# A change to a kernel

A Trainium2 kernel in raw Bass. Each change is traced through the code before it is run; then its result is given, and at the end why.

## The inputs

The reference program's inputs, by name, type and shape:

~~~text
x: float32 [6250, 256]
src: int32 [206250]
dst: int32 [206250]
edge_weight: float32 [206250]
L0_gnn_W: float32 [2, 256, 256]
L0_gnn_bias: float32 [256]
L0_ffn_gate_w: float32 [256, 16]
L0_ffn_gate_b: float32 [16]
L0_ffn_w1: float32 [16, 256, 512]
L0_ffn_b1: float32 [16, 512]
L0_ffn_w2: float32 [16, 512, 256]
L0_ffn_b2: float32 [16, 256]
L0_ffn_gamma: float32 [256]
L0_ffn_beta: float32 [256]
~~~

## The kernel

This version passes the check below. Parts that the changes do not touch are left out, as marked.

~~~python
from contextlib import ExitStack
import concourse.bass as bass
from concourse import mybir
ALU = mybir.AluOpType
ACT = mybir.ActivationFunctionType
AX_X = mybir.AxisListType.X
F32 = mybir.dt.float32
I32 = mybir.dt.int32
U32 = mybir.dt.uint32
P = 128
N = 6250
D = 256
DH = D // P
NE = 206250
EPS = 1e-5
W = -(-N // P)
LASTR = N - (W - 1) * P
NP = W * P
# ... lines 19 to 24 left out
TWIN = 60
SUB = 17
FIRST_SUB = 6
CB = 3
# ... lines 29 to 44 left out
    return sum(len(subs_of(k)) for k in range(c))
def puts_through(c, n):
    return sum(chunk_cols(k) for k in range(c % n, c + 1, n))
# ... lines 48 to 62 left out
LG = 7
LGS = W // LG
assert LG * LGS == W
PAIRS = -(-W // 2)
# ... lines 67 to 73 left out
def windows_of(a):
    return [v for v in (2 * a, 2 * a + 1) if v < W]
# ... lines 76 to 80 left out
    after = []
# ... lines 82 to 100 left out
SLOTS = 8
PIECE = 7
ORDER = [a for k in range(PAIRS // 2) for a in (PAIRS - 1 - k, k)] + [PAIRS // 2]
# ... lines 104 to 106 left out
X = 16
F = 512
FH = F // P
CAP = -(-N // P) * P + P
STEPS = (2 * N + X * (P - 1) + X) // P
SPARE = STEPS - -(-2 * N // P)
NSLOT = X * CAP + SPARE * P
ROW = D + 2
XR = 8
TG = 4
FILLS = X + SPARE
# ... lines 118 to 127 stand in the diff
        return
    eng.wait_ge(sem, value)
def wait_apart(eng, always, sem, value):
# ... lines 131 to 133 left out
    wait(eng, sem, value)
def tok_shape(i):
    v = windows_of(ORDER[i])
    return (LASTR if v[-1] == W - 1 else P), len(v)
def column_blocks(a, s0, s1):
    return [(v, range(max(s0, v), s1)) for v in windows_of(a)]
def last_blocks(a):
# ... lines 141 to 146 stand in the diff
        def sb(name, shape, dt=F32):
            return ctx.enter_context(nc.sbuf_tensor(name, shape, dt))
        def bank(name):
            return ctx.enter_context(nc.psum_tensor(name, [P, 512], F32))
        def sem(name):
            return ctx.enter_context(nc.semaphore(name))
        def sems(name, n):
            return [sem(f"{name}{i}") for i in range(n)]
# ... lines 155 to 162 left out
        moe_out = dram("moe_out", (MROWS, D))
        RING = SLOTS * PIECE * P
        room = sb("room", [P, RING + 2 * W * D])
        G = sb("G", [P, W, D])
# ... lines 167 to 170 left out
        TOK_AT = W2_AT + X * FH * D
        def yz(s):
            return YZ[:, :, W - 1 - s, :]
        def parts(base):
            used = [base]
            def part(n):
                used[0] += n
                return room[:, used[0] - n:used[0]]
            return part
        part = parts(0)
# ... lines 181 to 186 left out
        diff_id = part(P)
        s_rowi = [part(P).bitcast(I32) for _ in range(2)]
        s_row = [part(P) for _ in range(2)]
        s_same = part(P)
        s_same_below = part(P)
        ln_mv = part(2 * W).rearrange("p (w k) -> p w k", k=2)
        ln_small = part(6 * W).rearrange("p (k w) -> p k w", k=6)
        pad_i = part(3 * PADS)[0:1, :].bitcast(I32)
        part = parts(TOK_AT)
# ... lines 196 to 201 stand in the diff
        b2_r = [part(D) for _ in range(XR)]
        xsT = [part(D).rearrange("p (k t) -> p k t", t=P) for _ in range(2)]
        hT = [part(F).rearrange("p (k t) -> p k t", t=P) for _ in range(2)]
        xb = [part(D) for _ in range(2)]
        ys = [part(D) for _ in range(4)]
        assert 4 * DH * F + XR * (ROW + D) + 2 * (D + F + D) + 4 * D <= W2_AT
        part = parts(0)
# ... lines 209 to 222 left out
        both = [tokens_sb(f"both{b}", 2) for b in range(2)]
        routed = [tokens_sb(f"routed{b}", 2) for b in range(2)]
        place = tokens_sb("place", 2)
# ... lines 226 to 235 stand in the diff
        beta_sb = used[:, 4 * P + D:4 * P + 2 * D]
        idx_tmp = sb("idx_tmp", [P, 3, LC], I32)
        spare_at = sb("spare_at", [P, 2, LC], I32)
        zeros = sb("zeros", [P, ZEROS])
        ident = sb("ident", [P, P])
        below = sb("below", [P, P])
# ... lines 242 to 248 stand in the diff
        need = sb("need", [1, W])
        bad = sb("bad", [P, 4])
        bad_sum = sb("bad_sum", [P, 1])
# ... lines 252 to 256 left out
        stats = sb("stats", [P, LG, 6])
        tok_mv = [sb(f"tok_mv{b}", [P, FG, 2]) for b in range(2)]
        tok_small = [sb(f"tok_small{b}", [P, 6, FG]) for b in range(2)]
# ... lines 260 to 267 left out
        step_f = sb("step_f", [P, 4])
# ... lines 269 to 276 left out
        row_bank = [bank("row0"), bank("row1")]
# ... lines 278 to 298 left out
        x_in = sems("x_in", LGS)
# ... lines 300 to 307 left out
        ext_in = sems("ext_in", 3)
        deduped = sem("deduped")
        zeroed = sems("zeroed", ZS)
        put = sems("put", 4)
        a_in = sems("a_in", SLOTS)
# ... lines 313 to 316 left out
        slow_in = sems("slow_in", 5)
# ... lines 318 to 331 left out
        tok_scattered = sems("tok_scattered", 3)
        tok_copied = sem("tok_copied")
        tok_raised = sem("tok_raised")
        counted = sem("counted")
        tiles_ready = sem("tiles_ready")
        cumulated = sem("cumulated")
# ... lines 338 to 343 left out
        tails_blank = sems("tails_blank", X // TG)
        w2_in = sem("w2_in")
        xs_in = sems("xs_in", XR)
        b2_in = sems("b2_in", XR)
        w1_in = sems("w1_in", 4)
# ... lines 349 to 354 left out
        y_out = sems("y_out", 4)
        m_in = sems("m_in", FR)
        mixed = sem("mixed")
        var_known = sem("var_known")
        sd_known = sem("sd_known")
        mix_scaled = sem("mix_scaled")
# ... lines 361 to 366 stand in the diff
        def as_column(a):
            return a.rearrange("(p a) -> p a", a=1)
        def rows_of(a, first, n):
            return a[first * P:(first + n) * P, :].rearrange("(w p) d -> p w d", p=P)
        def over(t, offset, dims):
            return bass.AP(t.tensor, t.offset + offset, [list(t.ap[0])] + dims)
# ... lines 373 to 377 left out
        def load_ext(eng, c):
            e = ext[c % 3]
            n = chunk_cols(c) + 2 * TWIN
            wait(eng, deduped, subs_before(c - 2))
            if c in (0, CHUNKS - 1):
                eng.dma_start(e[:, :, 0:n], end_rows(ends0 if c == 0 else ends1, c)).then_inc(ext_in[c % 3], 48)
            else:
                for k, a in enumerate((src, dst, edge_weight)):
                    view = edge_rows(a, c)
                    target = e[:, k, 0:n].bitcast(F32) if k == 2 else e[:, k, 0:n]
                    eng.dma_start(target, view).then_inc(ext_in[c % 3], 16)
        def fill_window(eng, w, run=224):
            wait(eng, zeroed[w % ZS], 16 * (w // ZS))
            eng.dma_start(adj_w[w, :, 0:W * P].rearrange("p (a b) -> p a b", b=run),
                          over(zeros[:, :], 0, [[0, W * P // run], [1, run]])).then_inc(zeroed[w % ZS], 16)
        def blank_spare(eng):
            eng.dma_start(slot_in[X * CAP:NSLOT, :], blank[X * P:FILLS * P, :]).then_inc(spare_blank, 16)
# ... lines 395 to 403 left out
        def ring_count():
            used = [0]
# ... lines 406 to 410 left out
        def _(sp):
            for k, a in enumerate((src, dst, edge_weight)):
                target = ends0[k:k + 1, TWIN:END0]
                sp.dma_start(target.bitcast(F32) if k == 2 else target, as_row(a[0:REAL0])).then_inc(ends_copied, 16)
# ... lines 415 to 424 left out
            for target, row in ((bias_sb, gnn_bias), (gate_b_sb, gate_b)):
                sp.dma_start(target[:], as_row(row).partition_broadcast(P)).then_inc(params_in, 16)
            with nc.allow_non_contiguous_dma("one element per partition"):
                sp.dma_start(b1_sb[:].rearrange("p (e c) -> p e c", c=FH), b1.rearrange("e (c p) -> p e c", p=P)).then_inc(params_in, 16)
            for k, a in enumerate((src, dst, edge_weight)):
                target = ends1[k:k + 1, 0:REAL1]
# ... lines 431 to 463 left out
            def next_slot():
                i = take()
                wait(sp, a_used, i - SLOTS + 1)
# ... lines 467 to 476 left out
            for i, a in enumerate(ORDER):
# ... lines 478 to 480 left out
                if i == 1:
                    sp.wait_ge(a_used, W * (W // PIECE) + sum(len(jobs) for jobs in COLUMNS))
                    for target, row in ((gamma_sb, gamma), (beta_sb, beta)):
                        sp.dma_start(target, as_row(row).partition_broadcast(P)).then_inc(affine_in, 16)
# ... lines 485 to 496 left out
            for b in range(3):
                sp.wait_ge(tok_scattered[b], 16 * sum(2 * tok_shape(i)[1] for i in range(b, PAIRS, 3)))
            for s in range(STEPS):
# ... lines 500 to 505 left out
                x8 = s % XR
                wait(sp, y_out[s % 4], 16 * ((s - XR) // 4 + 1))
                sp.dma_start(xs[x8], slot_in[bass.ds(at, P), :]).then_inc(xs_in[x8], 16)
                sp.dma_start(b2_r[x8], b2[bass.ds(e, 1), :].partition_broadcast(P)).then_inc(b2_in[x8], 16)
                if s == 1:
                    load_w1(sp, s, e)
# ... lines 512 to 517 stand in the diff
                u = g % FR
                wait(sp, mixed, g - FR + 1)
                for k, y in enumerate((y_a, y_b)):
# ... lines 521 to 526 stand in the diff
        def _(pool):
            exact = True
            pool.iota(diff_id, [[-1, P]], base=0, channel_multiplier=1, allow_small_or_imprecise_dtypes=exact).then_inc(iotas, 1)
# ... lines 530 to 532 left out
            pool.iota(row_id[:], [[0, 1]], base=0, channel_multiplier=1, allow_small_or_imprecise_dtypes=exact).then_inc(iotas, 1)
            pool.iota(slot_base[:], [[CAP, X]], base=0, channel_multiplier=0, allow_small_or_imprecise_dtypes=exact).then_inc(iotas, 1)
            pool.iota(ids[:], [[1, W], [NP, 2]], base=0, channel_multiplier=W, allow_small_or_imprecise_dtypes=exact).then_inc(iotas, 1)
            pool.iota(fill_ids[:], [[P, FILLS]], base=2 * NP, channel_multiplier=1, allow_small_or_imprecise_dtypes=exact).then_inc(iotas, 1)
            pool.wait_ge(slow_known, 1)
            slow = pool.value_load(slow_i[0:1, 0:1], min_val=0, max_val=1)
            with pool.If(slow):
                for w in range(W - ZS, W):
                    pool.wait_ge(zeroed[w % ZS], 16 * (w // ZS + 1))
                with pool.Fori(0, NE // P + 1) as k:
                    wait_apart(pool, consts_ready, slow_put, k + 1)
                    pool.indirect_dma_start(adj[:, :], bass.IndirectOffsetOnAxis(ap=s_at[:, 0:1], axis=0),
                                            s_val[:, 0:1], None, compute_op=ALU.add).then_inc(slow_stored, 16)
# ... lines 546 to 572 left out
            for s in range(STEPS):
                u = s % 4
                pool.wait_ge(ys_kept, s + 1)
                pool.indirect_dma_start(moe_out[:, :], bass.IndirectOffsetOnAxis(ap=xs[s % XR][:, D:D + 1].bitcast(I32), axis=0),
                                        ys[u], None).then_inc(y_out[u], 16)
        @block.scalar
        def _(act):
# ... lines 580 to 589 left out
            for g in range(LGS):
                last = g == LGS - 1
# ... lines 592 to 600 left out
            def apply(w):
                act.wait_ge(ln_scaled, w // LG + 1)
                wait(act, xn_turned, w - 1)
                act.activation(xn[w % 2], G[:, w, :], ACT.Identity, scale=ln_small[:, 4, w:w + 1],
                               bias=ln_small[:, 5, w:w + 1]).then_inc(ln_applied, 1)
# ... lines 606 to 648 left out
            def tok_root(i):
                r, n = tok_shape(i)
                act.wait_ge(tok_var, i + 1)
                act.activation(tok_small[i % 2][0:r, 1, 0:n], tok_small[i % 2][0:r, 0, 0:n], ACT.Sqrt).then_inc(tok_sd, 1)
            def tok_norm(i):
                r, n = tok_shape(i)
                act.wait_ge(tok_scaled, i + 1)
                wait(act, tok_scattered[i % 3], 16 * sum(2 * tok_shape(k)[1] for k in range(i % 3, i, 3)))
                for k, signal in enumerate((tok_t, tok_copied)):
                    for m in range(n):
                        last = act.activation(tt[i % 3][0:r, m, k, 0:D], G[0:r, 2 * ORDER[i] + m, :], ACT.Identity,
                                              scale=tok_small[i % 2][0:r, 4, m:m + 1], bias=tok_small[i % 2][0:r, 5, m:m + 1])
                    last.then_inc(signal, 1)
# ... lines 662 to 665 left out
            def tok_keep_turned(i):
                r, n = tok_shape(i)
                act.wait_ge(t_turned, i + 1)
                wait(act, tok_gated, i - 1)
# ... lines 670 to 683 left out
            def keep_xs(s):
                act.wait_ge(xs_turned, s + 1)
                wait(act, up_done, s - 1)
                act.copy(xsT[s % 2], turn[:, 0:D].rearrange("p (k t) -> p k t", t=P)).then_inc(xs_kept, 1)
            def keep_h(s):
                e = expert_of(act, s)
                act.wait_ge(up_done, s + 1)
                wait(act, down_done, s - 1)
                for c in range(FH):
                    last = act.activation(hT[s % 2][:, c, :], row_bank[s % 2][:, c * P:(c + 1) * P], ACT.Relu,
                                          bias=b1_sb[:, bass.ds(e * FH + c, 1)])
                last.then_inc(h_kept, 1)
# ... lines 696 to 706 left out
            for s in range(STEPS):
                if s + 1 < STEPS:
                    keep_h(s + 1)
                if s + 2 < STEPS:
                    keep_xs(s + 2)
# ... lines 712 to 721 stand in the diff
                    act.dma_start(rows_of(out, i, n), o_t[g % FR][:, 0:n, :]).then_inc(stored[g % FR], 16)
# ... lines 723 to 731 stand in the diff
                last.then_inc(mix_used, 1)
                if g > 0:
                    mix_store(g - 1)
            mix_store(len(FGS) - 1)
        @block.vector
        def _(dve):
            pad3 = pad_i[:, :].rearrange("a (k n) -> a k n", k=3)
            for k, value in enumerate((PAD_SRC, PAD_DST, 0)):
# ... lines 740 to 743 left out
            dve.memset(zeros[:], 0.0).then_inc(fills, 1)
            dve.memset(G[:, W - 1, :], 0.0).then_inc(fills, 1)
            dve.memset(ones[:], 1.0)
# ... lines 747 to 754 stand in the diff
            def make_index(at, s, d, t0, t1, t2):
                dve.tensor_scalar(t0, s, P - 1, 13, ALU.bitwise_and, ALU.logical_shift_left)
                dve.tensor_scalar(t1, d, P - 1, None, ALU.bitwise_and)
# ... lines 758 to 798 left out
            def refine(small_, r, c0, c1):
                v, sd, a, t, s, z = (small_[0:r, k, c0:c1] for k in range(6))
                dve.drain()
                dve.tensor_tensor(t, a, a, ALU.mult)
                dve.drain()
                dve.tensor_tensor(t, t, v, ALU.mult)
                dve.drain()
                dve.tensor_scalar(t, t, -0.5, 1.5, ALU.mult, ALU.add)
                dve.drain()
                return dve.tensor_tensor(s, a, t, ALU.mult)
            def shift(small_, mv, r, c0, c1):
                dve.drain()
                return dve.scalar_tensor_tensor(out=small_[0:r, 5, c0:c1], in0=mv[0:r, c0:c1, 0], scalar=-1.0, in1=small_[0:r, 4, c0:c1],
                                                op0=ALU.mult, op1=ALU.mult)
            def ln_measure(g):
# ... lines 814 to 822 left out
                dve.tensor_scalar(ln_small[:, 0, cols], ln_mv[:, cols, 1], EPS, None, ALU.add).then_inc(ln_var, 1)
            def ln_scale(g):
# ... lines 825 to 827 left out
                shift(ln_small, ln_mv, P, g * LG, (g + 1) * LG).then_inc(ln_scaled, 1)
# ... lines 829 to 843 left out
            dve.tensor_reduce(bad_sum[:], bad[:], AX_X, ALU.add).then_inc(bad_ready, 1)
# ... lines 845 to 848 left out
            ln_measure(0)
            ln_measure(1)
            ln_scale(0)
            dedupe(1)
            ln_scale(1)
            dedupe(2)
            ln_measure(2)
            ln_measure(3)
            ln_scale(2)
            ln_scale(3)
            dedupe(3)
            ln_measure(4)
            ln_measure(5)
            ln_scale(4)
            ln_scale(5)
# ... lines 864 to 869 stand in the diff
                    for loaded in slow_in:
                        dve.wait_ge(loaded, 16 * k + 16)
                    for f, i in ((s_f[:, 0:1], s_src[:]), (s_f[:, 1:2], s_dst[:]), (s_row[0], s_rowi[0]), (s_row[1], s_rowi[1])):
                        dve.tensor_copy(f, i)
                    dve.drain()
                    dve.tensor_scalar(s_same, s_row[1], s_f[:, 1:2], None, ALU.is_equal)
                    dve.drain()
                    dve.scalar_tensor_tensor(out=s_same, in0=s_row[0], scalar=s_f[:, 0:1], in1=s_same, op0=ALU.is_equal, op1=ALU.mult)
# ... lines 878 to 901 left out
            def keep_row(w):
                dve.drain()
                dve.wait_ge(a_used, pieces(W // PIECE))
                dve.tensor_tensor(yz(w)[:, 0, :], row_bank[w % 2][:, D:2 * D], yz(w)[:, 0, :], ALU.add).then_inc(y_kept, 1)
                if w > 0:
                    dve.tensor_tensor(G[:, w, :], row_bank[w % 2][:, 0:D], G[:, w, :], ALU.add).then_inc(row_kept, 1)
                else:
                    dve.engine_nop().then_inc(row_kept, 1)
            def keep_column(q, a, n, count):
# ... lines 911 to 913 left out
                return dve.tensor_tensor(g_pair, col_bank[q % CB][:, 0:n * D].rearrange("p (n d) -> p n d", d=D), g_pair, ALU.add).then_inc(col_kept, 1)
# ... lines 915 to 928 left out
            def tok_measure(i, q):
# ... lines 930 to 935 left out
                for m in range(n):
                    dve.bn_aggr(tok_mv[i % 2][0:r, m, :], stats[0:r, m, :])
                dve.drain()
                wait(dve, tok_copied, i - 1)
                dve.tensor_scalar(tok_small[i % 2][0:r, 0, 0:n], tok_mv[i % 2][0:r, 0:n, 1], EPS, None, ALU.add).then_inc(tok_var, 1)
                dve.wait_ge(tok_sd, i + 1)
                dve.reciprocal(tok_small[i % 2][0:r, 2, 0:n], tok_small[i % 2][0:r, 1, 0:n])
                refine(tok_small[i % 2], r, 0, n)
                shift(tok_small[i % 2], tok_mv[i % 2], r, 0, n).then_inc(tok_scaled, 1)
# ... lines 945 to 950 stand in the diff
                dve.drain()
                for m in range(n):
# ... lines 953 to 956 left out
                dve.tensor_tensor(gaps[0:r, 2 * i:2 * i + n], top_v[0:r, 0:n, 1], top_v[0:r, 0:n, 0], ALU.subtract)
# ... lines 958 to 962 left out
                dve.tensor_tensor(chosen[i % 2][0:r, 0:2 * n, :], over(col_id[0:r, :], 0, [[0, 2 * n], [1, X]]),
                                  over(top_f[0:r, :, :], 0, [[1, 2 * n], [0, X]]), ALU.is_equal)
                dve.drain()
                by_tile = chosen[i % 2][0:r, 0:2 * n, :].rearrange("p (n k) e -> p n k e", k=2)
                dve.tensor_tensor(both[i % 2][0:r, 0:n, :], by_tile[:, :, 0, :], by_tile[:, :, 1, :], ALU.add)
                dve.drain()
                before, behind = routed[i % 2], routed[(i + 1) % 2]
# ... lines 970 to 976 stand in the diff
                rows = tt[i % 3][0:r, 0:n, :, :]
                dve.drain()
                dve.wait_ge(tok_raised, i + 1)
                dve.tensor_scalar(den[0:r, 0:n], gaps[0:r, 2 * i:2 * i + n], 1.0, None, ALU.add)
                dve.wait_ge(tok_copied, i + 1)
                dve.tensor_copy(rows[:, :, :, D].bitcast(I32), ids[0:r, 2 * ORDER[i]:2 * ORDER[i] + n, :])
# ... lines 983 to 994 left out
                if i >= 2:
                    dve.wait_ge(tok_scattered[(i - 2) % 3], 16 * sum(2 * tok_shape(k)[1] for k in range((i - 2) % 3, i - 1, 3)))
# ... lines 997 to 1006 left out
            dve.memset(done[:], 0.0).then_inc(counted, 1)
            def tiles_of(target, counts):
                dve.tensor_scalar(target, counts, 1.0 / P, (P - 1.0) / P - 0.498, ALU.mult, ALU.add)
                dve.drain()
                dve.tensor_scalar(target, target, ROUND, None, ALU.add)
                dve.drain()
                return dve.tensor_scalar(target, target, -ROUND, 1.0, ALU.add, ALU.max)
            tok_place(PAIRS - 1)
            dve.wait_ge(counted, 2)
# ... lines 1016 to 1036 stand in the diff
            dve.wait_ge(steps_turned, 1)
# ... lines 1038 to 1043 stand in the diff
                dve.wait_ge(b2_in[s % XR], 16 * (s // XR + 1))
                dve.tensor_tensor(xb[s % 2], x8[:, 0:D], b2_r[s % XR], ALU.add)
                dve.drain()
                dve.tensor_scalar(xb[s % 2], xb[s % 2], x8[:, D + 1:D + 2], None, ALU.mult)
                dve.drain()
                wait(dve, y_out[u], 16 * (s // 4))
                dve.wait_ge(down_done, s + 1)
                dve.scalar_tensor_tensor(out=ys[u], in0=col_bank[s % 2][:, 0:D], scalar=x8[:, D + 1:D + 2], in1=xb[s % 2],
                                         op0=ALU.mult, op1=ALU.add).then_inc(ys_kept, 1)
                if s == 7:
# ... lines 1054 to 1059 stand in the diff
                mv = tok_mv[g % 2]
                dve.drain()
                dve.wait_ge(mixed, g + 1)
                for m in range(n):
                    dve.bn_stats(stats[0:r, m, :], mix_at(g, m, r))
                dve.drain()
# ... lines 1066 to 1084 stand in the diff
                i, n = FGS[g]
                u, r = g % FR, (LASTR if i == W - 1 else P)
                dve.drain()
                dve.tensor_tensor(o_t[u][0:r, 0:n, :], o_t[u][0:r, 0:n, :], G[0:r, i:i + n, :], ALU.add).then_inc(out_ready, 1)
            for g in range(len(FGS)):
# ... lines 1090 to 1098 left out
        def _(pe):
            pe.wait_ge(consts_ready, 1)
            pe.wait_ge(bad_ready, 1)
            pe.matmul(small[:, 0:1], ones[:], bad_sum[:], start=True, stop=True).then_inc(bad_summed, 1)
            def turn_xn(w):
                pe.wait_ge(ln_applied, w + 1)
                wait(pe, xnT_kept, w - 1)
                for k in range(DH):
                    last = pe.transpose(col_bank[w % 2][:, k * P:(k + 1) * P], xn[w % 2][:, k * P:(k + 1) * P], ident[:])
                last.then_inc(xn_turned, 1)
            def project(w):
                pe.wait_ge(xnT_kept, w + 1)
                wait(pe, yz_kept, w - 1)
                for k in range(DH):
                    last = pe.matmul(row_bank[w % 2][:, :], xnT[w % 2][:, k, :], gw[:, k, :, :].rearrange("p h d -> p (h d)"),
                                     start=(k == 0), stop=(k == DH - 1))
                last.then_inc(xn_projected, 1)
# ... lines 1116 to 1123 left out
            with pe.If(slow):
                with pe.Fori(0, NE // P + 1) as k:
                    pe.wait_ge(slow_sel, k + 1)
                    pe.matmul(small[:, 0:1], s_same, s_w[:, 0:1], start=True, stop=True)
                    pe.matmul(small[:, 1:2], s_same_below, ones[:, 0:1], start=True, stop=True).then_inc(slow_summed, 1)
# ... lines 1129 to 1135 left out
            def sum_row(w):
                wait(pe, row_kept, w - 1)
                for s0 in range(0, W, PIECE):
                    slot = next_slot()
                    for s in range(s0, s0 + PIECE):
                        block_ = slot[:, (s - s0) * P:(s - s0 + 1) * P]
                        if s < w:
                            wait(pe, y_kept, s + 1)
                            last = pe.matmul(row_bank[w % 2][:, :].rearrange("p (h d) -> p h d", h=2), block_, yz(s),
                                             start=(s == 0), stop=(s == W - 1))
                        else:
                            last = pe.matmul(row_bank[w % 2][:, D:2 * D], block_, yz(s)[:, 1, :], start=(s == 0), stop=(s == W - 1))
                    last.then_inc(a_used, 1)
            def sum_column(q, a, s0, s1):
# ... lines 1150 to 1152 left out
                for n, (v, blocks) in enumerate(column_blocks(a, s0, s1)):
                    for s in blocks:
                        at = (n * (s1 - s0) + s - s0) * P
                        last = pe.matmul(col_bank[q % CB][:, n * D:(n + 1) * D], slot[:, at:at + P], yz(s)[:, 0, :],
                                         start=(s == blocks[0]), stop=(s == blocks[-1]))
                last.then_inc(a_used, 1)
            def sum_last(q, a, between):
                wait(pe, col_kept, q - CB + 1)
# ... lines 1161 to 1163 left out
                for m, (v, s0, s1) in enumerate(cuts):
                    slot = next_slot()
                    n = v - 2 * a
                    for s in range(s0, s1):
                        last = pe.matmul(col_bank[q % CB][:, n * D:(n + 1) * D], slot[:, (s - s0) * P:(s - s0 + 1) * P], yz(s)[:, 0, :],
                                         start=(s == first[v]), stop=(s == W - 1))
                    last.then_inc(a_used, 1)
# ... lines 1171 to 1178 left out
            def turn_t(i):
                r, n = tok_shape(i)
                pe.wait_ge(tok_t, i + 1)
                wait(pe, tT_kept, i)
                for m in range(n):
                    for k in range(DH):
                        last = pe.transpose(turn[:, (m * DH + k) * P:(m * DH + k) * P + r], tt[i % 3][0:r, m, 0, k * P:(k + 1) * P], ident[0:r, 0:r])
                last.then_inc(t_turned, 1)
            def gate(i):
                r, n = tok_shape(i)
                pe.wait_ge(tT_kept, i + 1)
                wait(pe, tok_chosen, i - 1)
                for m in range(n):
                    for k in range(DH):
                        last = pe.matmul(gate_at(i, r, m, 1), tT[i % 2][:, m * DH + k, 0:r], gate_w_sb[:, k, :],
                                         start=(k == 0), stop=(k == DH - 1))
                last.then_inc(tok_gated, 1)
            def rank(i):
                r, n = tok_shape(i)
                pe.wait_ge(tok_chosen, i + 1)
                wait(pe, tok_placed, i)
                target = small[0:r, 64:64 + n * X]
                pe.matmul(target, below[0:r, 0:r], both[i % 2][0:r, 0:n, :].rearrange("p n e -> p (n e)"), start=True, stop=False)
                pe.matmul(target, ones[:, 0:r], routed[i % 2][:, 0:n, :].rearrange("p n e -> p (n e)"), start=False, stop=True).then_inc(tok_ranked, 1)
            pe.wait_ge(params_in, 64)
            for i in range(PAIRS + 2):
                if i < PAIRS:
                    sum_last(q + i, ORDER[i], i - 2)
                elif i == PAIRS:
                    gate(i - 2)
                if 1 <= i <= PAIRS:
                    turn_t(i - 1)
                if i == PAIRS:
                    gate(i - 1)
                if 2 <= i <= PAIRS:
# ... lines 1214 to 1223 stand in the diff
            pe.transpose(small[0:1, P:2 * P], step_f[:, 0:1], ident[:]).then_inc(steps_turned, 1)
            def turn_xs(s):
                pe.wait_ge(xs_in[s % XR], 16 * (s // XR + 1))
                wait(pe, xs_kept, s)
                for k in range(DH):
                    last = pe.transpose(turn[:, k * P:(k + 1) * P], xs[s % XR][:, k * P:(k + 1) * P], ident[:])
                last.then_inc(xs_turned, 1)
            def up(s):
                wait(pe, h_kept, s - 1)
                pe.wait_ge(xs_kept, s + 1)
                pe.wait_ge(w1_in[s % 4], 16 * (s // 4 + 1))
                for c in range(FH):
                    for k in range(DH):
                        last = pe.matmul(row_bank[s % 2][:, c * P:(c + 1) * P], w1_r[s % 4][:, k, c * P:(c + 1) * P], xsT[s % 2][:, k, :],
                                         start=(k == 0), stop=(k == DH - 1))
                last.then_inc(up_done, 1)
            def down(s):
                e = expert_of(pe, s)
                wait(pe, ys_kept, s - 1)
                pe.wait_ge(h_kept, s + 1)
                for c in range(FH):
                    last = pe.matmul(col_bank[s % 2][:, 0:D], hT[s % 2][:, c, :], w2_sb[:, bass.ds(e * FH + c, 1), :],
                                     start=(c == 0), stop=(c == FH - 1))
                last.then_inc(down_done, 1)
# ... lines 1248 to 1252 left out
            for s in range(STEPS):
                if s + 1 < STEPS:
                    up(s + 1)
                if s + 2 < STEPS:
                    turn_xs(s + 2)
                down(s)
# ... lines 1259 to 1265 stand in the diff
                last.then_inc(mixed, 1)
_INS = ["x", "src", "dst", "edge_weight", "L0_gnn_W", "L0_gnn_bias", "L0_ffn_gate_w", "L0_ffn_gate_b", "L0_ffn_w1",
        "L0_ffn_b1", "L0_ffn_w2", "L0_ffn_b2", "L0_ffn_gamma", "L0_ffn_beta"]
# ... lines 1269 to 1282 left out
~~~

## The check

Each version is built for the chip and then run in the instruction-level simulator with its race detector on. The run must end, and the outputs must be finite and agree with the reference within bounds. A version can fail by a data race, a semaphore race, a deadlock, NaN or inf, wrong values, a read of memory that it has not written, or a refusal by the build. The simulator fills memory that was never written with NaN and refuses most reads of bytes that still belong to an earlier tile.

## Change 1, to the kernel above

~~~diff
--- before.py
+++ after.py
@@ -118,10 +118,24 @@
 MROWS = 2 * NP + FILLS * P
 assert STEPS <= P
 FG = 6
-SIZES = [2, 4, 6, 6, 6, 6, 6, 6, 4, 2]
-FGS = [(sum(SIZES[:k]), n) for k, n in enumerate(SIZES)]
+EARLY = 13
+EARLY_TILES = [v for a in ORDER[:EARLY] for v in windows_of(a)]
+LOW_END = max(v for v in EARLY_TILES if v < W // 2) + 1
+HIGH_START = min(v for v in EARLY_TILES if v > W // 2)
+assert sorted(EARLY_TILES) == list(range(LOW_END)) + list(range(HIGH_START, W))
+EARLY_TOKENS = sum(LASTR if v == W - 1 else P for v in EARLY_TILES)
+EARLY_STEPS = (2 * EARLY_TOKENS + X * (P - 1) + X) // P
+EG = 4
+EGS = [(i, EG) for i in range(0, LOW_END, EG)] + [(i, EG) for i in range(HIGH_START, W - 1, EG)]
+NEG = len(EGS)
+assert LOW_END % EG == 0 and (W - 1 - HIGH_START) % EG == 0 and NEG % 2 == 0
+PACE = 6
+EG0 = EARLY_STEPS + 10
+assert EG0 - 1 - XR >= EARLY_STEPS and EG0 + PACE * NEG < STEPS
+SIZES = [2, 4, 6, 6, 4, 2]
+FGS = [(LOW_END + sum(SIZES[:k]), n) for k, n in enumerate(SIZES)]
 FGS.insert(2, (W - 1, 1))
-assert sum(SIZES) == W - 1
+assert LOW_END + sum(SIZES) == HIGH_START and max(n for i, n in FGS) <= FG
 ROUND = 8388608.0
 def wait(eng, sem, value):
     if isinstance(value, int) and value <= 0:
@@ -141,6 +155,9 @@
     return [(v, max(v, LEVEL[a])) for v in windows_of(a)]
 def last_pieces(a):
     return [(v, s, min(W, s + PIECE)) for v, s0 in last_blocks(a) for s in range(s0, W, PIECE)]
+def early_turn(s):
+    g, k = divmod(s - EG0, PACE)
+    return (g, k) if 0 <= g <= NEG else (-1, -1)
 def build(nc, x, src, dst, edge_weight, gnn_w, gnn_bias, gate_w, gate_b, w1, b1, w2, b2, gamma, beta, out):
     ctx = ExitStack()
     with ctx:
@@ -196,6 +213,9 @@
         tt = [part(4 * ROW).rearrange("p (n k d) -> p n k d", n=2, k=2) for _ in range(3)]
         tT = [part(4 * P).rearrange("p (k t) -> p k t", t=P) for _ in range(2)]
         assert TOK_AT + 12 * ROW + 8 * P <= RING + 2 * W * D
+        part = parts(TOK_AT)
+        e_a, e_b = ([part(EG * D).rearrange("p (n d) -> p n d", d=D) for _ in range(2)] for _ in range(2))
+        assert TOK_AT + 4 * EG * D <= RING + 2 * W * D
         part = parts(0)
         w1_r = [part(DH * F).rearrange("p (k f) -> p k f", k=DH) for _ in range(4)]
         xs = [part(ROW) for _ in range(XR)]
@@ -226,10 +246,12 @@
         placed = tokens_sb("placed", 4)
         den = sb("den", [P, 2])
         used = tot_all[:, :]
-        tiles_T = used[0:X, 0:P]
-        tiles_C = used[:, P:P + 2 * X]
-        step_cmp = used[:, P + 2 * X:P + 3 * X]
-        step_cum = used[:, P + 3 * X:P + 4 * X]
+        X2 = 2 * X
+        tiles_T = used[0:X2, 0:P]
+        tiles_C = used[:, P:P + 2 * X2]
+        step_cmp = used[:, P + 2 * X2:P + 3 * X2]
+        step_lin = used[:, P + 3 * X2:P + 4 * X2]
+        step_exp = used[:, 4 * P + 2 * D + X:4 * P + 2 * D + X + X2]
         step_row = used[0:1, 2 * P:4 * P].bitcast(I32)
         fill_row = used[0:1, 4 * P + 2 * D:4 * P + 2 * D + X].bitcast(I32)
         gamma_sb = used[:, 4 * P:4 * P + D]
@@ -242,7 +264,10 @@
         ones = sb("ones", [P, P])
         col_id = sb("col_id", [P, X])
         row_id = sb("row_id", [P, 1])
-        tri_eye = sb("tri_eye", [X, 2 * X])
+        class_m = sb("class_m", [X2, 2 * X2])
+        class_t = sb("class_t", [X2, X2])
+        bin_step = sb("bin_step", [P, X2])
+        counts = sb("counts", [P, X2])
         slot_base = sb("slot_base", [P, X])
         base_row = sb("base_row", [1, W], I32)
         base_rowf = sb("base_rowf", [1, 2, W])
@@ -361,6 +386,9 @@
         mix_used = sem("mix_used")
         out_ready = sem("out_ready")
         stored = sems("stored", FR)
+        early_in = sems("early_in", 2)
+        early_summed = sem("early_summed")
+        early_stored = sems("early_stored", 2)
         block = ctx.enter_context(nc.Block())
         def as_row(a):
             return a.rearrange("(a n) -> a n", a=1)
@@ -512,6 +540,16 @@
                 if s >= 4:
                     sp.wait_ge(up_done, s - 3)
                     load_w1(sp, s, e)
+                g, k = early_turn(s + 1)
+                if k == 0 and g < NEG:
+                    if g == 0:
+                        for u in range(4):
+                            sp.wait_ge(y_out[u], 16 * len(range(u, EARLY_STEPS, 4)))
+                    wait(sp, early_summed, g - 1)
+                    wait(sp, early_stored[g % 2], 16 * (g // 2))
+                    for k, y in enumerate((e_a, e_b)):
+                        by_row = moe_out[k * NP:(k + 1) * NP, :].rearrange("(p w) d -> p w d", w=W)
+                        sp.dma_start(y[g % 2], by_row[:, EGS[g][0]:EGS[g][0] + EG, :]).then_inc(early_in[g % 2], 16)
             for u in range(4):
                 sp.wait_ge(y_out[u], 16 * len(range(u, STEPS, 4)))
             for g, (i, n) in enumerate(FGS):
@@ -521,6 +559,8 @@
                     r = LASTR if i == W - 1 else P
                     by_row = moe_out[k * NP:(k + 1) * NP, :].rearrange("(p w) d -> p w d", w=W)
                     sp.dma_start(y[u][0:r, 0:n, :], by_row[0:r, i:i + n, :]).then_inc(m_in[u], 16)
+            for u in range(2):
+                sp.wait_ge(early_stored[u], 16 * len(range(u, NEG, 2)))
             for u in range(FR):
                 sp.wait_ge(stored[u], 16 * len(range(u, len(FGS), FR)))
         @block.gpsimd
@@ -712,10 +752,23 @@
                 if s in (0, 1):
                     for e in (10 + 4 * s, 11 + 4 * s):
                         blank_tail(act, e)
+                g, k = early_turn(s)
+                if k == 0 and g > 0:
+                    act.wait_ge(out_ready, g)
+                    act.dma_start(rows_of(out, EGS[g - 1][0], EG), e_a[(g - 1) % 2]).then_inc(early_stored[(g - 1) % 2], 16)
+                if k == 2:
+                    act.wait_ge(var_known, g + 1)
+                    act.activation(tok_small[g % 2][:, 1, 0:EG], tok_small[g % 2][:, 0, 0:EG], ACT.Sqrt).then_inc(sd_known, 1)
+                if k == 3:
+                    act.wait_ge(mix_scaled, g + 1)
+                    for m in range(EG):
+                        last = act.activation(e_a[g % 2][:, m, :], e_a[g % 2][:, m, :], ACT.Identity, scale=tok_small[g % 2][:, 4, m:m + 1],
+                                              bias=tok_small[g % 2][:, 5, m:m + 1])
+                    last.then_inc(mix_used, 1)
             def mix_store(g):
                 i, n = FGS[g]
                 r = LASTR if i == W - 1 else P
-                act.wait_ge(out_ready, g + 1)
+                act.wait_ge(out_ready, NEG + g + 1)
                 if i == W - 1:
                     act.dma_start(out[i * P:N, :], o_t[g % FR][0:r, 0, :]).then_inc(stored[g % FR], 16)
                 else:
@@ -723,9 +776,9 @@
             for g, (i, n) in enumerate(FGS):
                 r = LASTR if i == W - 1 else P
                 small_ = tok_small[g % 2]
-                act.wait_ge(var_known, g + 1)
+                act.wait_ge(var_known, NEG + g + 1)
                 act.activation(small_[0:r, 1, 0:n], small_[0:r, 0, 0:n], ACT.Sqrt).then_inc(sd_known, 1)
-                act.wait_ge(mix_scaled, g + 1)
+                act.wait_ge(mix_scaled, NEG + g + 1)
                 for m in range(n):
                     last = act.activation(z_t[g % 2][0:r, m, :], mix_at(g, m, r), ACT.Identity, scale=small_[0:r, 4, m:m + 1],
                                           bias=small_[0:r, 5, m:m + 1])
@@ -747,8 +800,6 @@
             dve.memset(bad[:], 0.0)
             dve.wait_ge(iotas, 8)
             dve.tensor_scalar(ident[:], diff_id, 0.0, None, ALU.is_equal)
-            dve.tensor_scalar(tri_eye[:, X:2 * X], diff_id[0:X, 0:X], 0.0, None, ALU.is_equal)
-            dve.tensor_scalar(tri_eye[:, 0:X], diff_id[0:X, 0:X], 0.0, None, ALU.is_le)
             dve.tensor_scalar(below[:], diff_id, 0.0, None, ALU.is_lt)
             dve.drain()
             dve.memset(done[:], 0.0).then_inc(consts_ready, 1)
@@ -864,6 +915,15 @@
             ln_measure(6)
             ln_scale(6)
             dedupe(4)
+            apart = diff_id[0:X2, 0:X2]
+            dve.tensor_scalar(class_m[:, 0:X2], apart, -float(X), None, ALU.is_le)
+            dve.tensor_scalar(class_m[:, X2:2 * X2], apart, 0.0, -float(P), ALU.is_equal, ALU.mult)
+            dve.tensor_scalar(class_t[:, :], apart, 1.0 - X, float(P), ALU.is_equal, ALU.mult)
+            dve.memset(bin_step[:], 1.0)
+            dve.drain()
+            dve.scalar_tensor_tensor(out=class_m[:, 0:X2], in0=apart, scalar=0.0, in1=class_m[:, 0:X2], op0=ALU.is_le, op1=ALU.subtract)
+            dve.tensor_tensor(class_m[:, X2:2 * X2 - 1], class_m[:, X2:2 * X2 - 1], class_t[:, 0:X2 - 1], ALU.add)
+            dve.memset(bin_step[:, X - 1:X], 1.0 - X)
             slow = dve.value_load(slow_i[0:1, 0:1], min_val=0, max_val=1)
             with dve.If(slow):
                 with dve.Fori(0, NE // P + 1) as k:
@@ -945,6 +1005,8 @@
             def tok_choose(i):
                 r, n = tok_shape(i)
                 dve.drain()
+                if i == EARLY:
+                    dve.tensor_copy(counts[:, 0:X], routed[i % 2][:, 0, :])
                 dve.wait_ge(tok_gated, i + 1)
                 dve.tensor_tensor(logits[0:r, 0:n, :], gate_at(i, r, 0, n).rearrange("p (n e) -> p n e", e=X),
                                   over(gate_b_sb[0:r, :], 0, [[0, n], [1, X]]), ALU.add)
@@ -970,7 +1032,8 @@
                 if n > 1:
                     dve.tensor_tensor(before[:, 1, :], before[:, 0, :], both[i % 2][:, 0, :], ALU.add)
                     dve.drain()
-                last = dve.tensor_tensor(behind[:, 0, :], before[:, n - 1, :], both[i % 2][:, n - 1, :], ALU.add)
+                target = counts[:, X:X2] if i == PAIRS - 1 else behind[:, 0, :]
+                last = dve.tensor_tensor(target, before[:, n - 1, :], both[i % 2][:, n - 1, :], ALU.add)
                 last.then_inc(tok_chosen, 1)
             def tok_place(i):
                 r, n = tok_shape(i)
@@ -1016,21 +1079,22 @@
             dve.tensor_tensor(fill_row, row_bank[1][0:1, 3 * P:3 * P + X], slot_base[0:1, :], ALU.add)
             dve.drain()
             dve.memset(done[:], 0.0).then_inc(tails_known, 1)
-            tiles_of(tiles_T[:, :], row_bank[1][0:X, 0:P]).then_inc(tiles_ready, 1)
+            tiles_of(tiles_T[:, :], row_bank[1][0:X2, 0:P]).then_inc(tiles_ready, 1)
             dve.wait_ge(cumulated, 1)
-            dve.tensor_copy(tiles_C, row_bank[1][:, 2 * P:2 * P + 2 * X])
-            dve.drain()
-            dve.tensor_scalar(step_cmp, tiles_C[:, 0:X], row_id[:], None, ALU.is_le)
-            dve.drain()
-            dve.tensor_tensor(step_cum, step_cmp, tiles_C[:, X:2 * X], ALU.mult)
-            dve.tensor_reduce(step_f[:, 0:1], step_cmp, AX_X, ALU.add)
-            dve.drain()
-            dve.tensor_reduce(step_f[:, 1:2], step_cum, AX_X, ALU.add)
-            dve.drain()
-            dve.tensor_tensor(step_f[:, 2:3], row_id[:], step_f[:, 1:2], ALU.subtract)
-            dve.tensor_scalar(step_f[:, 3:4], step_f[:, 0:1], float(CAP), None, ALU.mult)
-            dve.drain()
-            dve.scalar_tensor_tensor(out=step_f[:, 3:4], in0=step_f[:, 2:3], scalar=float(P), in1=step_f[:, 3:4], op0=ALU.mult, op1=ALU.add)
+            dve.tensor_copy(tiles_C, row_bank[1][:, 2 * P:2 * P + 2 * X2])
+            dve.drain()
+            dve.tensor_scalar(step_cmp, tiles_C[:, 0:X2], row_id[:], None, ALU.is_le)
+            dve.drain()
+            dve.tensor_tensor(step_lin, step_cmp, tiles_C[:, X2:2 * X2], ALU.mult)
+            dve.tensor_tensor(step_exp, step_cmp, bin_step[:, :], ALU.mult)
+            dve.drain()
+            dve.tensor_reduce(step_f[:, 1:2], step_lin, AX_X, ALU.add)
+            dve.tensor_reduce(step_f[:, 0:1], step_exp, AX_X, ALU.add)
+            dve.drain()
+            dve.scalar_tensor_tensor(out=step_f[:, 2:3], in0=row_id[:], scalar=float(P), in1=step_f[:, 1:2], op0=ALU.mult, op1=ALU.add)
+            dve.drain()
+            dve.scalar_tensor_tensor(out=step_f[:, 3:4], in0=step_f[:, 0:1], scalar=float(CAP), in1=step_f[:, 2:3], op0=ALU.mult, op1=ALU.add)
+            dve.drain()
             dve.tensor_scalar(step_f[:, 0:1], step_f[:, 0:1], X - 1.0, None, ALU.min)
             dve.drain()
             dve.memset(done[:], 0.0).then_inc(steps_found, 1)
@@ -1038,6 +1102,32 @@
             dve.tensor_copy(step_row[:, :], small[0:1, 0:2 * P])
             dve.drain()
             dve.memset(done[:], 0.0).then_inc(steps_ready, 1)
+            def early_sum(g):
+                dve.drain()
+                dve.wait_ge(early_in[g % 2], 32 * (g // 2 + 1))
+                dve.tensor_tensor(e_a[g % 2], e_a[g % 2], e_b[g % 2], ALU.add).then_inc(early_summed, 1)
+            def early_measure(g):
+                mv = tok_mv[g % 2]
+                dve.drain()
+                for m in range(EG):
+                    dve.bn_stats(stats[:, m, :], e_a[g % 2][:, m, :])
+                dve.drain()
+                for m in range(EG):
+                    dve.bn_aggr(mv[:, m, :], stats[:, m, :])
+                dve.drain()
+                wait(dve, mix_used, g - 1)
+                dve.tensor_scalar(tok_small[g % 2][:, 0, 0:EG], mv[:, 0:EG, 1], EPS, None, ALU.add).then_inc(var_known, 1)
+            def early_scale(g):
+                dve.wait_ge(sd_known, g + 1)
+                dve.reciprocal(tok_small[g % 2][:, 2, 0:EG], tok_small[g % 2][:, 1, 0:EG])
+                refine(tok_small[g % 2], P, 0, EG)
+                shift(tok_small[g % 2], tok_mv[g % 2], P, 0, EG).then_inc(mix_scaled, 1)
+            def early_times(g):
+                dve.wait_ge(mix_used, g + 1)
+                dve.tensor_tensor(e_a[g % 2], e_a[g % 2], over(gamma_sb, 0, [[0, EG], [1, D]]), ALU.mult)
+            def early_add(g):
+                dve.drain()
+                dve.tensor_tensor(e_a[g % 2], e_a[g % 2], G[:, EGS[g][0]:EGS[g][0] + EG, :], ALU.add).then_inc(out_ready, 1)
             for s in range(STEPS):
                 u, x8 = s % 4, xs[s % XR]
                 dve.wait_ge(xs_in[s % XR], 16 * (s // XR + 1))
@@ -1054,6 +1144,18 @@
                     dve.wait_ge(affine_in, 32)
                 if s % 8 == 7 and s // 8 < LGS:
                     add_bias(s // 8, beta_sb[:, :])
+                g, k = early_turn(s)
+                if 0 <= g < NEG:
+                    if k == 0:
+                        early_sum(g)
+                    elif k == 1:
+                        early_measure(g)
+                    elif k == 2:
+                        early_scale(g)
+                    elif k == 4:
+                        early_times(g)
+                    elif k == 5:
+                        early_add(g)
             def mix_measure(g):
                 i, n = FGS[g]
                 r = LASTR if i == W - 1 else P
@@ -1066,19 +1168,19 @@
                 for m in range(n):
                     dve.bn_aggr(mv[0:r, m, :], stats[0:r, m, :])
                 dve.drain()
-                wait(dve, mix_used, g - 1)
+                dve.wait_ge(mix_used, NEG + g - 1)
                 dve.tensor_scalar(tok_small[g % 2][0:r, 0, 0:n], mv[0:r, 0:n, 1], EPS, None, ALU.add).then_inc(var_known, 1)
             def mix_scale(g):
                 i, n = FGS[g]
                 r = LASTR if i == W - 1 else P
-                dve.wait_ge(sd_known, g + 1)
+                dve.wait_ge(sd_known, NEG + g + 1)
                 dve.reciprocal(tok_small[g % 2][0:r, 2, 0:n], tok_small[g % 2][0:r, 1, 0:n])
                 refine(tok_small[g % 2], r, 0, n)
                 shift(tok_small[g % 2], tok_mv[g % 2], r, 0, n).then_inc(mix_scaled, 1)
             def mix_times(g):
                 i, n = FGS[g]
                 u, r = g % FR, (LASTR if i == W - 1 else P)
-                dve.wait_ge(mix_used, g + 1)
+                dve.wait_ge(mix_used, NEG + g + 1)
                 wait(dve, stored[u], 16 * (g // FR))
                 dve.tensor_tensor(o_t[u][0:r, 0:n, :], z_t[g % 2][0:r, 0:n, :], over(gamma_sb[0:r, :], 0, [[0, n], [1, D]]), ALU.mult)
             def mix_add(g):
@@ -1214,10 +1316,10 @@
                     rank(i - 2)
             rank(PAIRS - 1)
             pe.wait_ge(counted, 1)
-            pe.matmul(row_bank[1][0:1, 3 * P:3 * P + X], ones[:, 0:1], routed[PAIRS % 2][:, 0, :], start=True, stop=True)
-            pe.matmul(row_bank[1][0:X, 0:P], routed[PAIRS % 2][:, 0, :], ones[:], start=True, stop=True).then_inc(counted, 1)
+            pe.matmul(row_bank[1][0:1, 3 * P:3 * P + X], ones[:, 0:1], counts[:, X:X2], start=True, stop=True)
+            pe.matmul(row_bank[1][0:X2, 0:P], counts[:, :], ones[:], start=True, stop=True).then_inc(counted, 1)
             pe.wait_ge(tiles_ready, 1)
-            pe.matmul(row_bank[1][:, 2 * P:2 * P + 2 * X], tiles_T[:, :], tri_eye[:, :], start=True, stop=True).then_inc(cumulated, 1)
+            pe.matmul(row_bank[1][:, 2 * P:2 * P + 2 * X2], tiles_T[:, :], class_m[:, :], start=True, stop=True).then_inc(cumulated, 1)
             pe.wait_ge(steps_found, 1)
             pe.wait_ge(tok_placed, PAIRS)
             pe.transpose(small[0:1, 0:P], step_f[:, 3:4], ident[:])
@@ -1259,7 +1361,8 @@
             for g, (i, n) in enumerate(FGS):
                 u, r = g % FR, (LASTR if i == W - 1 else P)
                 pe.wait_ge(m_in[u], 32 * (g // FR + 1))
-                wait(pe, mix_used, g - 1)
+                if g >= 2:
+                    pe.wait_ge(mix_used, NEG + g - 1)
                 for m in range(n):
                     pe.matmul(mix_at(g, m, r), ident[0:r, 0:r], y_a[u][0:r, m, :], start=True, stop=False)
                     last = pe.matmul(mix_at(g, m, r), ident[0:r, 0:r], y_b[u][0:r, m, :], start=False, stop=True)
~~~

### Trace

1. The diff, in order.
- Constants: EARLY, EGS, EG0, PACE, SIZES, FGS.
- `early_turn`.
- `e_a`, `e_b` at TOK_AT in `room`.
- `used` is re-cut for 32 bins, with `step_lin` and `step_exp`.
- `class_m`, `class_t`, `bin_step`, `counts` replace `tri_eye`.
- Semaphores `early_in`, `early_summed`, `early_stored`.
- SP: early loads and final waits. ACT: early store, sqrt, normalise, and NEG offsets.
- DVE: `tri_eye` writes removed, class tables built after `dedupe(4)`, `counts` written, new step search, early functions, NEG offsets.
- PE: 32-row count matmuls and offset `mix_used`.

2. Constants. W = 49, LASTR = 106, PAIRS = 25, STEPS = 14548 // 128 = 113, SPARE = 15. ORDER[:13] is 24,0,23,1,22,2,21,3,20,4,19,5,18, which gives tiles 0..11 and 36..48. EARLY_TOKENS = 24·128+106 = 3178 and EARLY_STEPS = 8404 // 128 = 65. EGS starts are 0,4,8,36,40,44, so NEG = 6. EG0 = 75, 74-8 = 66 ≥ 65, and 75+36 = 111 < 113. SIZES sums to 24 and 12+24 = 36. Every assert holds.

3. Is the two-class order right? `diff_id[p,c]` is p-c. `class_m[:,0:32]` becomes (p-c ≤ 0) minus (p-c ≤ -16), so column c sums rows c-15..c. Column 3 gives L0..L3. Column 17 gives L2..L15 plus T0 and T1, the end of late expert 1. The second half has -128 on the diagonal and +128 at c = p+15. At bin 16 the offset is 128·(s - sum L + L0), the first late tile of expert 0. `bin_step[15]` = -15 returns the expert from 15 to 0. After bin 31 the expert is 16 and the offset is 128·(s-total), the spare area. Integers this small are exact in fp32. The arithmetic holds.

4. Who writes `counts`? At i = 13, `routed[1][:, 0, :]` holds pairs 0..12 and goes to columns 0..15 after a drain. At i = 24 the target is `counts[:, X:X2]`, followed by `tok_chosen`. `rank(24)` waits for `tok_chosen` 25 before PE reads them. All 32 columns are written first.

5. Each expert has at least one early tile because `tiles_of` ends in `ALU.max` with 1.0. Step s therefore still has expert ≤ s for the first 16 steps. The `tails_blank` waits are in lines left out. The early bound uses c+128 per expert, so 65 covers all early tiles.

6. Regions in `used`: tiles_C 128:192, step_cmp 192:224, step_lin 224:256, step_row 256:512, gamma and beta 512:1024, fill_row 1024:1040, step_exp 1040:1072. They are disjoint; the width of `tot_all` stands in lines left out. The 32-row PSUM outputs use columns 0:128 and 256:320 of row_bank[1], the fill row 384:400. Each is a complete single matmul, so a later start flag clears bits and no data, as the Trainium skill's PSUM page states.

7. Early loads. SP at s = 74 has g = 0 and waits `y_out[0]` at 272 (17 steps) and the others at 256. DVE's `y_out` wait keeps one scatter per semaphore in flight, so steps 0..64 have landed. Later scatters to `moe_out` touch other ids. Load g = 2 at s = 86 waits `early_summed` 1 and `early_stored[0]` 16. Load g = 5 at s = 104 waits 4 and `early_stored[1]` 32. Buffers and semaphores are safe.

8. Can the turns deadlock? For g = 0: sum 75, measure 76, scale 77, ACT sqrt 77, ACT normalise 78, times 79, add 80, store 81. DVE at 77 raises `ys_kept` to 78 before `early_scale`, so `down(77)` and `up(78)` proceed. For g = 5 the store falls at s = 111. At s = 112, k = 1, so ACT's unguarded k == 2 for g = 6 never occurs. SP needs the first store only at 86. The chain advances.

9. Shared rows. `early_measure(g)` waits `mix_used` g-1 before rewriting `tok_small[g % 2]`. The final g = 0 waits 5 (early g = 4, same parity), g = 1 waits 6. ACT's var, scaled and ready waits all carry NEG. `e_a` goes DMA, DVE, ACT, DVE, DMA with `early_in`, `mix_scaled`, `mix_used` and `out_ready` between. `add_bias` for the early tiles ends by s = 55. Closed by those waits.

10. New reads of `diff_id`. It is `part(P)` from `parts(0)` of `room`, the storage whose base is RING (7168 floats of adjacency slots) followed by 2·W·D for YZ. Its previous printed readers stood before `consts_ready`. Now `apart = diff_id[0:X2, 0:X2]` is read four times after `dedupe(4)`. Who orders the next writer of those bytes after these reads?

11. The next writer is a ring-slot load by SP (or a YZ write, if the part lies higher). `next_slot` has `wait(sp, a_used, i - SLOTS + 1)`, which skips for the first 8 slots, so the whole ring is filled before any `a_used`. Those loads need finished scatters, which hang on `deduped` counts raised before the class operations. The class operations carry no `then_inc`. DVE's next printed signals outside the slow branch are in `keep_row`, which itself waits `a_used`, that is, after the first loads. `ln_scaled` and `bad_ready` also come earlier.

12. Could a later DVE signal close it? Lines 878 to 901 and SP's 431 to 463 are left out. Nothing printed shows such a signal, nor the exact offset of `diff_id`. Under the skill's architecture page, engines are ordered only by semaphores, so a late DVE read and a DMA write there stay unordered even if time usually separates them.

13. Weighing. Step search, early pipeline and final offsets all close. The table build after `dedupe(4)` reads scratch that the ring reuses, with no visible release. A data race between DVE's read of `diff_id` and SP's ring load is the likeliest first failure. A pass remains possible if a left-out line makes SP wait on DVE after that point.

Verdict before the run: it fails with a data race (chance of passing: 48 in 100).

### Result

The version failed with a data race.

~~~text
RaceCondition: Single-core race (core 0)
WRITE(room) without proper synchronization with prior op READ(room) which is DVE instruction #298, but this WRITE is only synchronized with DVE instructions through #269. The current op is SDMA packets on HWDGE queue of SP (qSPDynamicHW) engines 0,1,2,3,4,5,6,7,8,9,10,11,12,13,14,15 (#34 on engine 0).
Prior Instruction I-18310 : DVE TensorScalarPtr out=[dt.float32@class_m_set:[[64, 32], [1, 32]]] in=[dt.float32@room_set+5409:[[32256, 32], [1, 32]], 0, dt.float32@class_m_set:[[64, 32], [1, 32]]] op0=AluOpType.is_le reverse0=False op1=AluOpType.subtract reverse1=False apply_transpose=False is_tensor_scalar_addr=False is_scalar_tensor_tensor=True is_tensor_tensor_scan=False negate_second_output=False 
Current Instruction I-142 :  SP DMACopy out=[dt.float32@room_set+5376:[[32256, 128], [1, 896]]] in=[dt.float32@adj_set+5376:[[8192, 128], [1, 896]]] queue=qSPDynamicHW mode=Copy oob_is_err=True cce_op=AluOpType.bypass single_packet=False ant_dge_precooked=True  update:S[a_in6]+=16
~~~

## Trying a fix

Steps 10 to 12 found this fault. DVE #298, the `is_le` and `subtract` operation, reads `diff_id` at room 5409; SP's DMA with `a_in6` writes columns 5376 to 6271, ordered only behind DVE #269. The reads need to precede `consts_ready`, as the removed `tri_eye` reads did.

~~~diff
--- before.py
+++ after.py
@@ -802,4 +802,13 @@
             dve.tensor_scalar(ident[:], diff_id, 0.0, None, ALU.is_equal)
             dve.tensor_scalar(below[:], diff_id, 0.0, None, ALU.is_lt)
+            apart = diff_id[0:X2, 0:X2]
+            dve.tensor_scalar(class_m[:, 0:X2], apart, -float(X), None, ALU.is_le)
+            dve.tensor_scalar(class_m[:, X2:2 * X2], apart, 0.0, -float(P), ALU.is_equal, ALU.mult)
+            dve.tensor_scalar(class_t[:, :], apart, 1.0 - X, float(P), ALU.is_equal, ALU.mult)
+            dve.memset(bin_step[:], 1.0)
+            dve.drain()
+            dve.scalar_tensor_tensor(out=class_m[:, 0:X2], in0=apart, scalar=0.0, in1=class_m[:, 0:X2], op0=ALU.is_le, op1=ALU.subtract)
+            dve.tensor_tensor(class_m[:, X2:2 * X2 - 1], class_m[:, X2:2 * X2 - 1], class_t[:, 0:X2 - 1], ALU.add)
+            dve.memset(bin_step[:, X - 1:X], 1.0 - X)
             dve.drain()
             dve.memset(done[:], 0.0).then_inc(consts_ready, 1)
@@ -916,13 +925,4 @@
             ln_scale(6)
             dedupe(4)
-            apart = diff_id[0:X2, 0:X2]
-            dve.tensor_scalar(class_m[:, 0:X2], apart, -float(X), None, ALU.is_le)
-            dve.tensor_scalar(class_m[:, X2:2 * X2], apart, 0.0, -float(P), ALU.is_equal, ALU.mult)
-            dve.tensor_scalar(class_t[:, :], apart, 1.0 - X, float(P), ALU.is_equal, ALU.mult)
-            dve.memset(bin_step[:], 1.0)
-            dve.drain()
-            dve.scalar_tensor_tensor(out=class_m[:, 0:X2], in0=apart, scalar=0.0, in1=class_m[:, 0:X2], op0=ALU.is_le, op1=ALU.subtract)
-            dve.tensor_tensor(class_m[:, X2:2 * X2 - 1], class_m[:, X2:2 * X2 - 1], class_t[:, 0:X2 - 1], ALU.add)
-            dve.memset(bin_step[:, X - 1:X], 1.0 - X)
             slow = dve.value_load(slow_i[0:1, 0:1], min_val=0, max_val=1)
             with dve.If(slow):
~~~

All four reads of `diff_id` now follow `iotas` at 8 and precede the drain in front of `consts_ready`, where the passing kernel read it too. The inner drain keeps the table order, and the tables have storage of their own, so nothing overwrites them before PE reads. No semaphore count changes. The remaining risk is a fault this race hid: the early loads of `moe_out` beside later indirect scatters, or room regions in left-out lines. A pass is more likely than not. Chance of passing: 76 in 100.

The patched version passed the check.

The pass confirms that reads of `diff_id` before `consts_ready` are ordered ahead of the ring load; the lines by which that order reaches SP's load are left out, so this rests on the pass. The patched version was not run on a chip. It cures the fault, adds no wait and gives up nothing of the change, whose early pipeline passed with it. "The reads need to precede `consts_ready`" is too strong: any later DVE signal on which SP's load depends would serve. "before PE reads" fits `class_m` alone; DVE reads `class_t` and `bin_step`.

## Why change 1 failed

The rule is that of the Trainium skill's architecture page: engines are ordered only by semaphores. A DVE read of bytes that a DMA rewrites needs a DVE signal after it that reaches the load. A slot's release wait gives none on the first round. Before the change, the `consts_ready` signal followed the printed reads. A chip could load adjacency data under the read and build wrong class tables; that was not run.

The trace in hindsight. The forecast was right. Steps 10 and 11 decided it: the moved use of `diff_id`, and a ring load whose slot wait is skipped. The result settles the open doubts of step 12: `diff_id` lies in ring slot 6, and no later DVE signal orders the load.

Step 11 is false in "so the whole ring is filled before any `a_used`": the skipped waits permit eight loads before a release but do not force PE to wait for all eight. That `keep_row` "itself waits `a_used`, that is, after the first loads" likely holds for seven pieces, slots 0 to 6, which still includes the slot that failed; the body of `pieces` is left out. The claim that `deduped` holds those loads back rested on left-out lines. The other writer that step 11 allows, a YZ write, is not borne out.

Step 6 is false in calling both PSUM outputs 32-row: only the one in columns 0:128 has 32 rows, while the one in columns 256:320 is written on all 128 partitions. This slip has no bearing on the result.

Step 8 is false in "so `down(77)` and `up(78)` proceed". `down(77)` waits only for `ys_kept` 76, and DVE waits for `down_done` 78 before it raises `ys_kept` to 78, so `down(77)` comes first; `up(78)` waits for no `ys_kept`. Step 3 is too broad in "+128 at c = p+15": the add stops before the last column, so row 16 gives column 31 no +128, and the offset 128·(s-total) needs that. Neither bears on the result.

The patched version passes with the step search, early turns and final offsets unaltered, which agrees with step 13's finding that they close.

To carry over. When a change adds a late read of setup scratch that shares bytes with a DMA ring, check that a semaphore signalled after that read reaches the first load into those bytes, since the ring's own release wait is skipped on its first round.
